# A change to a kernel

A Trainium2 kernel in raw Bass. Each change is traced through the code before it is run; then its result is given, and at the end why.

## The inputs

From the reference program:

~~~python
kernel_name = 'mk_adaln_d1_jaxref_r8_71baa8'
_drawn_inputs = setup_inputs
def setup_inputs(seed: int=0):
    np.random.seed(seed)
    _w = jnp.asarray
    def _L0_attn_setup():
        import jax, jax.numpy as jnp
        import numpy as np
        HIDDEN = 256
        KEY = 256
        EPS = 1e-05
        key = jax.random.key(seed)
        k1, k2, k3 = jax.random.split(key, 3)
        B, S = (4, 256)
        x = jax.random.normal(k1, (B, S, HIDDEN), dtype=jnp.float32)
        bq = 1.0 / np.sqrt(HIDDEN)
        qkv = jax.random.uniform(k2, (HIDDEN, KEY * 3), minval=-bq, maxval=bq, dtype=jnp.float32)
        bo = 1.0 / np.sqrt(KEY)
        o_proj = jax.random.uniform(k3, (KEY, HIDDEN), minval=-bo, maxval=bo, dtype=jnp.float32)
        gamma = jnp.ones((HIDDEN,), dtype=jnp.float32)
        beta = jnp.zeros((HIDDEN,), dtype=jnp.float32)
        return {'x': x, 'qkv': qkv, 'o_proj': o_proj, 'gamma': gamma, 'beta': beta}
    _L0_attn_in = _L0_attn_setup()
    def _L0_ffn_setup():
        import jax, jax.numpy as jnp
        import numpy as np
        TOP_K = 4
        key = jax.random.key(seed)
        ks = jax.random.split(key, 8)
        B, S, D, E, H, HS = (2, 256, 256, 16, 128, 512)
        scaled = lambda k, shape, fan: jax.random.normal(k, shape, jnp.float32) * fan ** (-0.5)
        return {'x': jax.random.normal(ks[0], (B, S, D), jnp.float32), 'w_router': scaled(ks[1], (D, E), D), 'we1': scaled(ks[2], (E, D, H), D), 'we3': scaled(ks[3], (E, D, H), D), 'we2': scaled(ks[4], (E, H, D), H), 'ws1': scaled(ks[5], (D, HS), D), 'ws3': scaled(ks[6], (D, HS), D), 'ws2': scaled(ks[7], (HS, D), HS)}
    _L0_ffn_in = _L0_ffn_setup()
    _L0_c = _w((lambda *s: np.random.randn(*s).astype(np.float32) * 0.05)(2, 256))
    _L0_wmod = _w((lambda *s: np.random.randn(*s).astype(np.float32) * 0.05)(256, 6 * 256) * 256 ** (-0.5))
    _d = {'L0_attn_x': _L0_attn_in['x'], 'L0_attn_qkv': _L0_attn_in['qkv'], 'L0_attn_o_proj': _L0_attn_in['o_proj'], 'L0_attn_gamma': _L0_attn_in['gamma'], 'L0_attn_beta': _L0_attn_in['beta'], 'L0_ffn_w_router': _L0_ffn_in['w_router'], 'L0_ffn_we1': _L0_ffn_in['we1'], 'L0_ffn_we3': _L0_ffn_in['we3'], 'L0_ffn_we2': _L0_ffn_in['we2'], 'L0_ffn_ws1': _L0_ffn_in['ws1'], 'L0_ffn_ws3': _L0_ffn_in['ws3'], 'L0_ffn_ws2': _L0_ffn_in['ws2'], 'L0_c': _L0_c, 'L0_wmod': _L0_wmod}
    _x0 = _d['L0_attn_x']
    _d['L0_attn_x'] = jax.random.normal(jax.random.fold_in(jax.random.key(seed), 1), (2, 1024, 256), dtype=_x0.dtype)
    del _x0
    return _d
def setup_inputs(seed=0):
    import zlib
    import numpy as np
    out = dict(_drawn_inputs(seed))
    spreads = {'L0_attn_gamma': (1.0, 0.6), 'L0_attn_beta': (0.0, 0.8)}
    factors = {'L0_attn_qkv': 5.127,
     'L0_attn_o_proj': 5.288,
     'L0_ffn_w_router': 3.585,
     'L0_ffn_we1': 3.366,
     'L0_ffn_we3': 3.273,
     'L0_ffn_we2': 3.227,
     'L0_ffn_ws1': 7.321,
     'L0_ffn_ws3': 6.899,
     'L0_ffn_ws2': 6.845}
    for name, (base, spread) in spreads.items():
        noise = np.random.default_rng([zlib.crc32(name.encode()), seed]).standard_normal(out[name].shape)
        drawn = base * np.exp(spread * noise) if base else spread * noise
        out[name] = jnp.asarray(drawn.astype(out[name].dtype))
    for name, factor in factors.items():
        out[name] = (out[name] * factor).astype(out[name].dtype)
    return out
~~~

## The kernel

This version passes the check below. Parts that the changes do not touch are left out, as marked.

~~~python
from contextlib import ExitStack
import concourse.bass as bass
from concourse import mybir
F32 = mybir.dt.float32
F32R = mybir.dt.float32r
I32 = mybir.dt.int32
U32 = mybir.dt.uint32
ALU = mybir.AluOpType
ACT = mybir.ActivationFunctionType
AX = mybir.AxisListType
PE_ENGINE, SP_ENGINE, DVE_ENGINE = mybir.EngineType.PE, mybir.EngineType.SP, mybir.EngineType.DVE
P = 128
D = 256
DC = D // P
B, S = 2, 1024
T = B * S
NT = S // P
TILES = B * NT
E = 16
TOPK = 4
# ... lines 21 to 24 left out
TB = 512
NB = T // TB
BT = TB // P
# ... lines 28 to 39 left out
ORDER = (0, 1, 2, 3, 4, 5, 8, 6, 9, 7, 10, 11, 12, 13, 14, 15)
AT = tuple(ORDER.index(tile) for tile in range(TILES))
# ... lines 42 to 51 left out
NTL = (T * TOPK - E) // P + E + 1
NPAIR = NTL // 2
UNITS_SH = NB * SH
RING = 4
# ... lines 56 to 60 left out
def loads_of(n):
    return sum(len(tiles_of(m)) for m in range(n % RING, n + 1, RING))
# ... lines 63 to 65 left out
RINGED = NPAIR - OWN
def own_loads():
    return sum(len(tiles_of(n)) for n in range(RINGED, NPAIR))
OWN_BEHIND = {5 + 3 * m: RINGED + m for m in range(OWN)}
# ... lines 70 to 75 stand in the diff
    return tile if tile < NT + BT else tile - NT - BT
UNITS_OF = [index // BT + 1 for index in (index_of(t) for t in range(TILES))]
UNITS = sum(UNITS_OF)
def units_of(t):
    first, i = sum(UNITS_OF[:t]), index_of(t)
# ... lines 81 to 84 left out
def token_runs():
# ... lines 86 to 90 left out
        else:
            runs.append([t, token, 1])
# ... lines 93 to 99 stand in the diff
def norms_of(s):
    if s < 0:
# ... lines 102 to 115 left out
def adaln_block(nc, x, qkv, o_proj, gamma, beta, w_router, we1, we3, we2, ws1, ws3, ws2, c_in, wmod, out):
# ... lines 117 to 119 left out
    with ctx:
        def sem(name):
            return ctx.enter_context(nc.semaphore(name))
        ORIGIN = (nc.sbuf_base + 31) // 32 * 32
        A, Bq, C, X1, HR = 0, 15360, 32768, 40960, 45056
        MISC = 49664
        free = [MISC]
        def at(name, where, shape, dt=F32):
            return nc.alloc_sbuf_tensor_at(name, list(shape), dt, offset=ORIGIN + 4 * where)
        def sb(name, shape, dt=F32):
            n = 1
            for m in shape[1:]:
                n *= m
            where = free[0]
            free[0] += (n + 7) // 8 * 8
            return at(name, where, shape, dt)
# ... lines 136 to 142 left out
        wmod_sb = at("wmod_sb", A + 2048, [P, DC, 6 * D])
# ... lines 144 to 147 left out
        xf = at("xf", A + 8704, [P, 2, DC, P])
        probs = at("probs", A + 9216, [P, 2, S])
# ... lines 150 to 156 stand in the diff
        w_hi_r = at("w_hi_routed", Bq + 3072, [P, E, WX], F32R)
        act_g = at("act_g", Bq + 15360, [P, 2, TB])
# ... lines 159 to 180 left out
        x1 = at("x1", X1, [P, TILES, D])
        hrow = at("hrow", HR, [P, TILES, ROW])
        hrow_i = hrow[:].bitcast(I32)
        empty = at("empty", HR + (TILES - 1) * ROW, [P, ROW])
        xs = at("xs", HR, [P, RING, 2, ROW])
        xs_own = [at(f"xs_own{n}", where, [P, ROW]) for n, where in enumerate(
# ... lines 187 to 192 stand in the diff
        gate_b = sb("gate_b", [P, B, D])
        ident = sb("ident", [P, P])
        ident_r = sb("ident_r", [P, P], F32R)
# ... lines 196 to 204 stand in the diff
        aside = at("aside", free[0] + 8 * E, [P, 2, NTL])
# ... lines 206 to 212 stand in the diff
        table_out = sb("table_out", [P, 1])
# ... lines 214 to 222 left out
        region = sb("region", [P, E])
# ... lines 224 to 230 stand in the diff
        above = sb("above", [P, BT, E])
# ... lines 232 to 235 left out
        in_group = sb("in_group", [P, E, 1])
# ... lines 237 to 239 left out
        over = at("over", free[0], [P, E, E])
# ... lines 241 to 273 left out
        ps = ctx.enter_context(nc.psum_tensor("ps", [P, 8, BANK], F32))
        X0, Y0, Y1, TR = 4, 6, 7, 6
# ... lines 276 to 281 left out
        LG_AT, RANK_AT, COUNT_AT = D, D + 4 * E, D + 8 * E
        def pv_side(t, at_, n):
            bank = Y1 if t == TILES - 1 else 2 * (t % 2) + 1
            return ps[:, bank, at_:at_ + n]
        s_ld_c, s_ld_cols, s_ld_qkv, s_ld_o, s_ld_wr = (sem(n) for n in (
            "ld_c", "ld_cols", "ld_qkv", "ld_o", "ld_wr"))
        s_ld_wmod = [sem(f"ld_wmod{n}") for n in range(3)]
# ... lines 289 to 296 stand in the diff
            "mod1", "gate_a_raw", "gate_a", "mod_cols", "gate_b_raw"))
        s_gb = sem("gate_b")
        s_table, s_eps = sem("act_table"), sem("eps")
        s_constr, s_wqk_mm, s_wvo_mm, s_wvo_raw, s_wvf = (sem(n) for n in (
            "const_r", "wqk_mm", "wvo_mm", "wvo_raw", "wvo_gated"))
        s_wqk, s_wvo_hi, s_wvo_lo = (sem(n) for n in ("wqk", "wvo_hi", "wvo_lo"))
        tl = {n: sem("t_" + n) for n in (
# ... lines 304 to 308 left out
        s_veps, s_rstd = sem("variance_eps"), sem("inverse_std")
        s_q, s_qhi, s_qlo = (sem(n) for n in ("query_mm", "query_hi", "query_lo"))
# ... lines 311 to 315 left out
        s_rt, s_shifted, s_rexp, s_lg_mm, s_rank_read = (sem(n) for n in (
            "router_chain", "shifted", "router_exp", "last_logits_mm", "rank_read"))
        s_chosen, s_carry, s_rank_mm, s_slots, s_tv, s_places_mm, s_places = (sem(n) for n in (
            "chosen", "carry", "rank_mm", "slots", "tile_values", "places_mm", "places"))
        s_empty, s_regions, s_ones2 = sem("empty_row"), sem("empty_regions"), sem("router_const")
        s_sent = sem("rows_sent")
        s_whi_s, s_wlo_s, s_whi_r, s_wlo_r = (sem(n) for n in (
            "w_hi_shared", "w_lo_shared", "w_hi_routed", "w_lo_routed"))
        s_ab, s_y, s_silu, s_g, s_gated, s_shared = (sem(n) for n in (
            "gate_up_mm", "down_mm", "silu", "g", "shared_gated", "shared_added"))
        s_xs = [sem(f"xs_loaded{n}") for n in range(RING)]
        s_own, s_kept = sem("own_places_loaded"), sem("ends_kept")
        s_back = [sem(f"y_sent{n}") for n in range(RING)]
        s_rxT, s_rxhi, s_rxlo, s_rgu, s_rsilu, s_rg, s_rgT, s_rghi, s_rglo, s_rdown, s_ry = (sem("r_" + n) for n in (
            "xT", "xhi", "xlo", "gate_up", "silu", "g", "gT", "ghi", "glo", "down", "y"))
        s_yin = [[sem(f"y_in{k}_{b}") for b in range(NB)] for k in (1, 2, 3)]
        s_mark_const, s_marks = sem("mark_const"), sem("marks")
        s_sum, s_scaled, s_done = sem("sums"), sem("rows_scaled"), sem("tiles_done")
        x_t = x.rearrange("b (i p) d -> b i p d", p=P)
        out_t = out.rearrange("b (i p) d -> (b i) p d", p=P)
        def load_routed(eng, first, end, sem_):
            for c in range(DC):
                rows = slice(c * P, (c + 1) * P)
                for w, to in ((we1, w1_at(c)), (we3, w3_at(c))):
                    eng.dma_start(w_raw_r[:, first:end, to:to + H],
                                  w[first:end, rows, :].rearrange("e p h -> p e h")).then_inc(sem_, 16)
            eng.dma_start(w_raw_r[:, first:end, W2:WX], we2[first:end].rearrange("e p d -> p e d")).then_inc(sem_, 16)
        def rows_of(n):
            if n < RINGED:
                return [xs[:, n % RING, i, :] for i in tiles_of(n)]
            return [xs_own[2 * (n - RINGED) + i][:] for i in tiles_of(n)]
        def rows_loaded(eng, n):
            if n < RINGED:
# ... lines 349 to 370 stand in the diff
            def empty_regions(first):
                regions = xg[0:E * CAP, :].rearrange("(e r) w -> r e w", r=CAP)
                sp.dma_start(regions[0:P, first:first + E // 4],
                             empty[:].rearrange("p (e w) -> p e w", e=1).broadcast_to((P, E // 4, ROW))
# ... lines 375 to 383 left out
            sp.wait_ge(s_gb_mm, B)
            sp.wait_ge(s_wvo_mm, 1)
            for c in range(DC):
                rows = slice(c * P, (c + 1) * P)
                sp.dma_start(w_raw_s[:, :, w1_at(c):w1_at(c) + H],
                             ws1[rows, :].rearrange("p (e h) -> p e h", h=H)).then_inc(s_ld_s, 16)
                sp.dma_start(w_raw_s[:, :, w3_at(c):w3_at(c) + H],
                             ws3[rows, :].rearrange("p (e h) -> p e h", h=H)).then_inc(s_ld_s, 16)
# ... lines 392 to 400 left out
            for n, (first, end) in enumerate(LOADS):
# ... lines 402 to 407 left out
                load_routed(sp, first, end, s_ld_w[n])
            sp.wait_ge(s_places, 3)
# ... lines 410 to 416 stand in the diff
                    row = sp.snap(of[i], min_val=0, max_val=XG_ROWS - P)
                    sp.dma_start(rows_of(n)[i], xg[bass.ds(row, P), :]).then_inc(loaded, 16)
            for n in range(RINGED):
                if n % 8 == 0:
                    sp.load(place, places[0:1, 2 * n:2 * n + 16])
                if n == 0:
                    sp.wait_ge(s_sent, 16 * TILES * TOPK)
                if n >= RING:
                    sp.wait_ge(s_rxlo, n - RING + 1)
                load_rows(n, place[2 * (n % 8):2 * (n % 8) + 2], s_xs[n % RING])
                if n in OWN_BEHIND:
                    m = OWN_BEHIND[n]
                    sp.load(own_place, places[0:1, 2 * m:2 * m + 2])
                    if m == RINGED:
                        sp.wait_ge(s_y, UNITS_FIRST)
# ... lines 432 to 440 stand in the diff
            for b in range(NB - 1):
                sp.wait_ge(s_done, b + 1)
                for t in range(b * BT, (b + 1) * BT):
# ... lines 444 to 454 stand in the diff
            nc.gpsimd.memset(ident[:], 1.0).then_inc(s_const, 1)
            nc.gpsimd.memset(mask_raw[:], 0.0).then_inc(s_const, 1)
            nc.gpsimd.memset(minus_half[:], -0.5).then_inc(s_const, 1)
            pool.wait_ge(s_const, 3)
            pool.wait_ge(s_eps, 1)
            nc.gpsimd.affine_select(out=ident[:], in_=ident[:], compare_op=ALU.is_equal, fill=0.0, base=0,
                                    pattern=[[-1, P]], channel_multiplier=1).then_inc(s_const, 1)
            nc.gpsimd.affine_select(out=mask_raw[:], in_=mask_raw[:], compare_op=ALU.is_ge, fill=MASKED,
                                    base=0, pattern=[[-1, P]], channel_multiplier=1).then_inc(s_const, 1)
            nc.gpsimd.memset(empty[:], 0.0).then_inc(s_empty, 1)
            def router_constants():
                nc.gpsimd.memset(ones[:], 1.0).then_inc(s_ones2, 1)
                nc.gpsimd.memset(earlier[:], 1.0).then_inc(s_ones2, 1)
                nc.gpsimd.memset(carry[:], 0.0).then_inc(s_ones2, 1)
# ... lines 469 to 548 left out
            for r in range(RING):
                nc.gpsimd.memset(sent_all[:, :, r:r + 1], 16.0 * loads_of(NPAIR - RING + r)).then_inc(s_mark_const, 1)
            send(TILES * TOPK - sent[0])
            for n in range(NPAIR):
                r = n % RING
                pool.wait_ge(s_ry, n + 1)
# ... lines 555 to 561 stand in the diff
                act.dma_start(wmod_sb[:, :, 2 * n * D:2 * (n + 1) * D],
                              wmod[:, 2 * n * D:2 * (n + 1) * D].rearrange("(c p) n -> p c n", p=P)
                              ).then_inc(s_ld_wmod[n], 16)
            tables = [0]
            def load_table(func):
                act.wait_ge(s_eps, 1)
                if tables[0]:
                    act.wait_ge(s_table, tables[0])
                nc.scalar.activation(table_out[:], eps[:], func).then_inc(s_table, 1)
# ... lines 571 to 578 stand in the diff
            act.wait_ge(s_const, 5)
            nc.scalar.activation(ident_r[:], ident[:], ACT.Copy).then_inc(s_constr, 1)
            nc.scalar.activation(mask_r[:], mask_raw[:], ACT.Copy).then_inc(s_constr, 1)
            act.wait_ge(s_wt_mm, 1)
            nc.scalar.activation(wT_sb[:, 0, :, :], ps[:, 6, :].rearrange("p (k c) -> p k c", k=DC), ACT.Copy
                                 ).then_inc(s_wt_a, 1)
# ... lines 585 to 590 stand in the diff
            def wvo_copy():
                act.wait_ge(s_wvo_mm, 1)
                nc.scalar.activation(wT_sb[:, 2, :, :], ps[:, 7, :].rearrange("p (c d) -> p c d", c=DC), ACT.Copy
                                     ).then_inc(s_wvo_raw, 1)
            def wvo_split(b):
                act.wait_ge(s_wvf, b + 1)
                nc.scalar.activation(wvo_hi[:, b, :, :], wT_sb[:, b, :, :], ACT.Copy).then_inc(s_wvo_hi, 1)
            def gate_a_copy():
                act.wait_ge(s_ga_mm, 2)
                nc.scalar.activation(mod_a[:, 1, 2 * D:3 * D], ps[:, 3, 0:D], ACT.Copy).then_inc(s_ga_raw, 1)
# ... lines 601 to 604 left out
            def split_shared(e):
                act.wait_ge(s_ld_s, 5 * 16)
                act.wait_ge(s_wvo_lo, B)
                nc.scalar.activation(w_hi_s[:, e, 0:W2], w_raw_s[:, e, 0:W2], ACT.Copy).then_inc(s_whi_s, 1)
            def split_routed(e):
                act.wait_ge(s_ld_w[LOAD_OF[e]], 5 * 16)
                done(act, "pv", TILES - 1)
                nc.scalar.activation(w_hi_r[:, e, :], w_raw_r[:, e, :], ACT.Copy).then_inc(s_whi_r, 1)
# ... lines 613 to 656 left out
            for s in range(FIRST, LAST + 1):
# ... lines 658 to 667 left out
                if 0 <= t < TILES:
                    for u, first, n in units_of(t):
# ... lines 670 to 672 left out
                        nc.scalar.activation(pT_hi[:, u % PT_RING, 0:n * P], ps[:, X0 + u % 2, 0:n * P],
                                             ACT.Copy).then_inc(tl["pthi"], 1)
# ... lines 675 to 684 left out
                t = s + 2
# ... lines 686 to 692 stand in the diff
                                                    scale=cols[:, 0, c:c + 1], bias=cols[:, 1, c:c + 1])
# ... lines 694 to 709 left out
                if 0 <= t < TILES:
                    if t in QUERY_FIRST:
                        act.wait_ge(s_q, t)
                        done(act, "scores", t - 2)
                        nc.scalar.activation(q_of(Q_HI, t), ps[:, Y1, D:2 * D], ACT.Copy).then_inc(s_qhi, 1)
# ... lines 715 to 763 left out
            def g_rows_hi(n):
                act.wait_ge(s_rgT, n + 1)
                nc.scalar.activation(gT_hi[:, n % 2].rearrange("p i t -> p (i t)"), ps[:, 2 + n % 2, 0:2 * P],
                                     ACT.Copy).then_inc(s_rghi, 1)
            def silu_rows(n):
                act.wait_ge(s_rgu, n + 1)
                nc.scalar.activation(r_silu[:, n % 2], ps[:, n % 2, :].rearrange("p (i w) -> p i w", i=2)[:, :, 0:H],
                                     ACT.Silu).then_inc(s_rsilu, 1)
# ... lines 772 to 780 stand in the diff
            for n in range(NPAIR + 2):
                if n < NPAIR:
# ... lines 783 to 791 left out
            for n in range(UNITS_FIRST + 1, UNITS_SH):
# ... lines 793 to 805 stand in the diff
                                      ).then_inc(s_wt_d, 1)
            def modulation1(b):
                dve.wait_ge(s_mod1_mm, b + 1)
                nc.vector.tensor_copy(mod_a[:, b, 0:D], ps[:, b, 0:D]).then_inc(s_mod1, 1)
                nc.vector.tensor_scalar(mod_a[:, b, D:2 * D], ps[:, b, D:2 * D], 1.0, None, ALU.add
                                        ).then_inc(s_mod1, 1)
            gates = [0]
            def gate(dst, src, tmp):
                def then(ins):
                    gates[0] += 1
                    ins.then_inc(s_gt, 1)
                then(nc.vector.tensor_scalar(tmp, src, 0.0, 2.0, ALU.is_ge, ALU.mult))
                if src is not dst:
                    then(nc.vector.tensor_scalar(dst, src, -1.0, GATE_FLOOR, ALU.mult, ALU.max))
                    dve.wait_ge(s_gt, gates[0])
                    then(nc.vector.scalar_tensor_tensor(out=dst, in0=src, scalar=GATE_FLOOR, in1=dst, op0=ALU.max,
                                                        op1=ALU.max))
                else:
                    dve.wait_ge(s_gt, gates[0])
                    then(nc.vector.scalar_tensor_tensor(out=dst, in0=dst, scalar=-1.0, in1=dst, op0=ALU.mult,
                                                        op1=ALU.max))
                    dve.wait_ge(s_gt, gates[0])
                    then(nc.vector.tensor_scalar(dst, dst, GATE_FLOOR, None, ALU.max))
                dve.wait_ge(s_gt, gates[0])
                return nc.vector.scalar_tensor_tensor(out=dst, in0=tmp, scalar=-1.0, in1=dst, op0=ALU.add,
                                                      op1=ALU.mult)
            def gate_a(b):
                dst = mod_a[:, b, 2 * D:3 * D]
# ... lines 834 to 894 left out
            def link(ins):
                chain[0] += 1
                ins.then_inc(s_rt, 1)
            def settle():
                dve.wait_ge(s_rt, chain[0])
# ... lines 900 to 910 left out
            def route_choose(g):
# ... lines 912 to 933 left out
                nc.vector.tensor_tensor(chosen[:], chosen[:], above[:], ALU.add).then_inc(s_chosen, 1)
            def route_count(g):
                dve.wait_ge(s_chosen, g + 1)
                link(nc.vector.tensor_tensor_scan(flat(nth), flat(reset_e), flat(chosen), 0.0, ALU.mult, ALU.add))
# ... lines 938 to 944 stand in the diff
                dve.wait_ge(s_rank_mm, g + 1)
                if g < NG - 1:
                    done(dve, "pv", RANKED_AT[g])
                src = ps[:, Y1, RANK_AT:RANK_AT + BT * E] if g == NG - 1 else pv_side(RANKED_AT[g], RANK_AT, BT * E)
# ... lines 949 to 977 left out
            def route_places():
                count, tiles_of, upto, from_, past, own, a1, a2 = (tb[:, n, :] for n in range(8))
# ... lines 980 to 1012 left out
                settle()
                link(nc.vector.tensor_scalar(tv[:, 4:5], tv[:, 4:5], 0.0, None, ALU.max))
                settle()
                link(nc.vector.scalar_tensor_tensor(out=tv[:, 5:6], in0=tv[:, 0:1], scalar=float(CAP), in1=tv[:, 4:5],
# ... lines 1017 to 1033 stand in the diff
                    return ps[first:end, Y0, n * NTL:(n + 1) * NTL]
                dve.wait_ge(s_places_mm, 1)
                for m in range(3):
                    nc.vector.tensor_copy(places[0:1, m * NTL:(m + 1) * NTL], column(m, 0, 1)).then_inc(s_places, 1)
# ... lines 1038 to 1052 left out
            def g_step(n):
                bank, whole = unit(n)
                dve.wait_ge(s_silu, n + 1)
                nc.vector.scalar_tensor_tensor(out=whole, in0=whole, scalar=1.0 / (TOPK + 1), in1=ps[:, bank + 1, :],
                                               op0=ALU.mult, op1=ALU.mult).then_inc(s_g, 1)
# ... lines 1058 to 1078 left out
            def add_place(b, k):
                y = whole(b)
                dve.wait_ge(s_yin[k - 1][b], 32 if k == 1 else 16)
                if k > 1:
                    summed()
                then(nc.vector.tensor_tensor(y[0], y[0], y[k], ALU.add))
# ... lines 1085 to 1117 left out
            def norm1_centred(c):
                done(dve, "stat1", c)
                done(dve, "resid", c - 2)
                done(dve, "xn", c - 2)
                if index_of(c) == 0:
                    dve.wait_ge(s_mod1, 2 * (row_of(c) + 1))
                nc.vector.scalar_tensor_tensor(out=h[:, c % 2, :], in0=x_in[:, c % 4, :],
                                               scalar=mv[:, 0, c % 4, 0:1], in1=mod_a[:, row_of(c), D:2 * D],
                                               op0=ALU.subtract, op1=ALU.mult).then_inc(tl["u"], 1)
            def norm1_scaled(c):
                inverted(dve, 1, c)
                done(dve, "u", c)
                nc.vector.scalar_tensor_tensor(out=h[:, c % 2, :], in0=h[:, c % 2, :],
                                               scalar=rstd[:, 0, c % 4:c % 4 + 1], in1=mod_a[:, row_of(c), 0:D],
                                               op0=ALU.mult, op1=ALU.add).then_inc(tl["h"], 1)
# ... lines 1133 to 1143 stand in the diff
            stats2(0)
            stats_end(2, 0, "shift2")
            norm1_centred(1)
# ... lines 1147 to 1300 left out
            def g_rows(n):
# ... lines 1302 to 1306 left out
                for i in tiles_of(n):
                    nc.vector.scalar_tensor_tensor(out=r_g[:, n % 2, i, :], in0=r_silu[:, n % 2, i, :],
                                                   scalar=ends[:, n, i, 1:2],
                                                   in1=ps[:, n % 2, i * D + H:(i + 1) * D], op0=ALU.mult,
                                                   op1=ALU.mult).then_inc(s_rg, 1)
            g_step(UNITS_FIRST)
# ... lines 1313 to 1318 stand in the diff
                    x_lo_rows(1)
                if n + 2 < NPAIR:
# ... lines 1321 to 1328 stand in the diff
            add_place(1, 2)
            add_place(2, 2)
            add_place(0, 3)
# ... lines 1332 to 1346 left out
        def _(pe):
            def split3(dst, w, x_, first, last):
                nc.tensor.matmul(dst, w[0], x_[0], start=first, stop=False)
                nc.tensor.matmul(dst, w[0], x_[1], start=False, stop=False)
# ... lines 1351 to 1368 stand in the diff
                    for c in range(DC):
# ... lines 1370 to 1375 stand in the diff
                for k in range(DC):
# ... lines 1377 to 1381 left out
            pe.wait_ge(s_wt_a, 2)
            pe.wait_ge(s_ld_o, 16)
            for c in range(DC):
                for k in range(DC):
                    last = nc.tensor.matmul(ps[:, 7, c * D:(c + 1) * D], wT_sb[:, 2, k, c * P:(c + 1) * P],
# ... lines 1387 to 1393 stand in the diff
            def modulation2():
                pe.wait_ge(s_ld_wmod[2], 16)
                for half in range(2):
                    for m in range(DC):
                        n0 = (3 + half) * D + m * P
# ... lines 1399 to 1427 left out
            def rank(g, to):
# ... lines 1429 to 1432 left out
                by_tile = to.rearrange("p (t e) -> p t e", e=E)
                nc.tensor.matmul(to, earlier[:], chosen[:].rearrange("p t e -> p (t e)"), start=True, stop=False)
                for t in range(BT - 1):
# ... lines 1436 to 1446 stand in the diff
                    last = nc.tensor.matmul(ps[:, Y0, n * NTL:(n + 1) * NTL], tv[:, what:what + 1].broadcast_to((P, P)),
                                            ident[:, 0:NTL], start=True, stop=True)
                last.then_inc(s_places_mm, 1)
            def gate_up(n):
# ... lines 1451 to 1456 left out
                first = unit(n)[0]
# ... lines 1458 to 1465 left out
            def down(n, tiles=range(BT)):
                b, e = divmod(n, SH)
                pe.wait_ge(s_g, n + 1)
                for j in tiles:
# ... lines 1470 to 1472 left out
                    tok = slice(j * P, (j + 1) * P)
                    last = nc.tensor.matmul(to, unit(n)[1][:, tok], w_raw_s[:, e, W2:WX],
                                            start=(e == 0 and b < NB - 1 and j % 2 == 0), stop=(e == SH - 1),
                                            skip_group_check=True)
# ... lines 1477 to 1483 stand in the diff
                                     skip_group_check=True)
            for s in range(FIRST, LAST + 1):
                if s == -1:
                    modulation1()
# ... lines 1488 to 1505 left out
                if 0 <= t < TILES:
# ... lines 1507 to 1517 left out
                    for first in range(0, i + 1, BT):
                        end = min(first + BT, i + 1)
                        dst = ps[:, 2 * (t % 2) + first // BT, :]
# ... lines 1521 to 1547 left out
                if 0 <= t < TILES:
# ... lines 1549 to 1551 left out
                    def values(bank):
                        done(pe, "xlo", t)
                        if index_of(t) == 0:
                            pe.wait_ge(s_wvo_lo, row_of(t) + 1)
                        for c in range(DC):
                            last = split3(ps[:, bank, 0:D], [m[:, c, :] for m in mine],
                                          (wvo_hi[:, row_of(t), c, :], wvo_lo[:, row_of(t), c, :]), c == 0, c == DC - 1)
                        return last
# ... lines 1560 to 1688 left out
            for n in range(NPAIR + 2):
# ... lines 1690 to 1697 left out
                if 0 <= n - 1 < NPAIR:
                    g_back(n - 1)
                if 0 <= n - 2:
                    rows_down(n - 2, of[n - 2])
# ... lines 1702 to 1708 stand in the diff
            down(UNITS_FIRST + 1)
            gate_up(UNITS_FIRST + 3)
            place_sum(3, False)
# ... lines 1712 to 1734 left out
~~~

## The check

Each version is built for the chip and then run in the instruction-level simulator with its race detector on. The run must end, and the outputs must be finite and agree with the reference within bounds. A version can fail by a data race, a semaphore race, a deadlock, NaN or inf, wrong values, a read of memory that it has not written, or a refusal by the build. The simulator fills memory that was never written with NaN and refuses most reads of bytes that still belong to an earlier tile.

## Change 1, to the kernel above

~~~diff
--- before.py
+++ after.py
@@ -70,6 +70,14 @@
 def kept(n):
     return sum(len(tiles_of(m)) for m in range(n + 1))
 TAIL = 3
+NG = TILES // BT
+GROUP_OF = [max(AT[b * BT:(b + 1) * BT]) // BT for b in range(NB)]
+ENDS = TOPK + NG - 1
+def end_of_place(k, b):
+    if k < TOPK - 1 or GROUP_OF[b] == NG - 1:
+        return k
+    return TOPK + GROUP_OF[b]
+ADDED_AHEAD = {NPAIR - 3: NB - 1, NPAIR - 2: 0, NPAIR - 1: 1}
 def slot_of(tile):
     if tile < NT:
         return tile
@@ -93,7 +101,6 @@
     return runs
 TOKEN_RUNS = token_runs()
 ROUTER_CONSTANTS = 10 + len(TOKEN_RUNS)
-NG = TILES // BT
 SENDS = {9: 4, 10: 4, 11: 4, 12: 4, 13: 4, 14: 4, 15: 4, 16: 4}
 RANKED_AT = (7, 11, 15)
 RESIDUAL_BY_VECTOR = 12
@@ -150,7 +157,8 @@
         mod_a = at("mod_a", A + 11264, [P, B, 3 * D])
         SCR = A + 13824
         gate_tmp = at("gate_tmp", SCR, [P, B, D])
-        silu_b = at("silu_b", SCR + 512, [P, B, DC, P])
+        rows_c = at("rows_c", SCR + 512, [B * DC, P])
+        rows_gb = at("rows_gb", SCR + 640, [2 * DC, P])
         mask_raw = at("mask_raw", SCR + 1280, [P, P])
         RP = A + 12800
         rpool = at("rpool", RP, [P, Bq + 17408 - RP], F32R)
@@ -187,6 +195,7 @@
             (C + 2560, C + 6144, C + 6144 + ROW, C + 6144 + 2 * ROW,
              *range(Bq + 15360, Bq + 15360 + 7 * ROW, ROW)))]
         y_sb = at("y_sb", HR + RING * 2 * ROW, [P, RING, 2, D])
+        y_own = at("y_own", HR, [P, RING, 2, D])
         y_in = [at(f"y_in{k}", where, [P, TILES, D]) for k, where in enumerate(
             (A + 6144, A + 6144 + TILES * D, Bq + 3072, Bq + 3072 + TILES * D))]
         mod_cols = sb("mod_cols", [P, B, 2, DC])
@@ -196,9 +205,10 @@
         MARKS = free[0]
         mask_r = sb("mask_r", [P, P], F32R)
         first_of = at("first_of", MARKS, [P, 1, NPAIR])
-        sent_all = at("sent_all", MARKS + 40, [P, TOPK, RING])
-        passed = at("passed", MARKS + 56, [P, TOPK, RING])
-        marks = at("marks", MARKS + 72, [P, TOPK, RING], I32)
+        sent_all = at("sent_all", MARKS + 40, [P, 1, RING])
+        passed = at("passed", MARKS + 48, [P, ENDS, RING])
+        marks = at("marks", MARKS + 80, [P, ENDS, RING], I32)
+        last_tile = at("last_tile", MARKS + 112, [P, ENDS, 1])
         earlier = sb("earlier", [P, P])
         ones = sb("ones", [P, P])
         tb = at("tb", free[0], [P, 8, E])
@@ -206,7 +216,7 @@
         dest = aside[:, 1, :].bitcast(I32)
         h2f = sb("h2f", [P, 2, DC, P])
         wr = sb("wr", [P, DC, E])
-        cols = sb("cols", [P, 4, DC])
+        cols = sb("cols", [P, 2, DC])
         silu_c = sb("silu_c", [P, B, DC])
         minus_half = sb("minus_half", [P, 1])
         eps = sb("eps", [P, 1])
@@ -224,7 +234,7 @@
         steps = sb("steps", [P, E])
         lane = sb("lane", [P, 1])
         slot_u = sb("slot_u", [P, TILES, TOPK], I32)
-        carry = sb("carry", [P, 2, E])
+        carry = sb("carry", [P, NG + 1, E])
         lg = sb("lg", [P, 2, BT, E])
         top8 = sb("top8", [P, BT, 8])
         ends = at("ends", free[0], [P, NPAIR, 2, 2])
@@ -289,8 +299,8 @@
         s_ld_s, s_ld_w = sem("ld_w_shared"), [sem(f"ld_w{n}") for n in range(len(LOADS))]
         s_x = [sem(f"x_loaded{n}") for n in range(4)]
         s_out = sem("out_stored")
-        s_const, s_ones, s_siluc, s_silub, s_gt, s_wt_mm, s_wt_a, s_wt_d = (sem(n) for n in (
-            "const", "ones", "siluc", "silub", "gate_chain", "wT_mm", "wT_act", "wT_dve"))
+        s_const, s_turned, s_siluc, s_gamma_beta, s_gt, s_wt_mm, s_wt_a, s_wt_d = (sem(n) for n in (
+            "const", "rows_turned", "siluc", "gamma_beta", "gate_chain", "wT_mm", "wT_act", "wT_dve"))
         s_mod1_mm, s_ga_mm, s_cols_mm, s_gb_mm = (sem(n) for n in (
             "mod1_mm", "gate_a_mm", "mod_cols_mm", "gate_b_mm"))
         s_mod1, s_ga_raw, s_ga, s_cols, s_gb_raw = (sem(n) for n in (
@@ -349,22 +359,25 @@
                 eng.wait_ge(s_xs[n % RING], 16 * loads_of(n))
             else:
                 eng.wait_ge(s_own, 16 * own_loads())
+        def y_of(n):
+            if n < NPAIR - RING:
+                return y_sb[:, n % RING]
+            return y_own[:, n - (NPAIR - RING)]
         def whole(b):
             return [m[:, b * BT:(b + 1) * BT, :] for m in y_in]
         block = ctx.enter_context(nc.Block())
         @block.sync
         def _(sp):
-            with nc.allow_non_contiguous_dma(reason="small column loads"):
-                sp.dma_start(cols[:, 2:2 + B, :], c_in.rearrange("b (c p) -> p b c", p=P)).then_inc(s_ld_c, 16)
+            sp.dma_start(rows_c[:], c_in.rearrange("b (c p) -> (b c) p", p=P)).then_inc(s_ld_c, 16)
             def token_tile(t):
                 done(sp, "resid", t - 4)
                 sp.dma_start(x_in[:, t % 4, :], x_t[row_of(t), index_of(t)]).then_inc(s_x[t % 4], 16)
+            token_tile(0)
             sp.dma_start(qkv_sb[:], qkv.rearrange("(c p) n -> p c n", p=P)).then_inc(s_ld_qkv, 16)
-            token_tile(0)
-            with nc.allow_non_contiguous_dma(reason="small column loads"):
-                sp.dma_start(cols[:, 0, :], gamma.rearrange("(c p) -> p c", p=P)).then_inc(s_ld_cols, 16)
-                sp.dma_start(cols[:, 1, :], beta.rearrange("(c p) -> p c", p=P)).then_inc(s_ld_cols, 16)
-            for t in range(1, 4):
+            token_tile(1)
+            sp.dma_start(rows_gb[0:DC, :], gamma.rearrange("(c p) -> c p", p=P)).then_inc(s_ld_cols, 16)
+            sp.dma_start(rows_gb[DC:2 * DC, :], beta.rearrange("(c p) -> c p", p=P)).then_inc(s_ld_cols, 16)
+            for t in range(2, 4):
                 token_tile(t)
             with nc.allow_non_contiguous_dma(reason="short rows"):
                 sp.dma_start(wr[:], w_router.rearrange("(c p) e -> p c e", p=P)).then_inc(s_ld_wr, 16)
@@ -410,7 +423,7 @@
             place = [nc.alloc_register(SP_ENGINE, f"place{n}") for n in range(16)]
             sp.wait_ge(s_marks, 1)
             counts = [[sp.value_load(marks[0:1, k, r:r + 1], min_val=32, max_val=16 * loads_of(NPAIR - RING + r))
-                       for r in range(RING)] for k in range(TOPK)]
+                       for r in range(RING)] for k in range(ENDS)]
             own_place = [nc.alloc_register(SP_ENGINE, f"own_place{n}") for n in range(2)]
             def load_rows(n, of, loaded):
                 for i in tiles_of(n):
@@ -432,9 +445,10 @@
                         sp.wait_ge(s_shared, UNITS_FIRST // SH)
                     load_rows(m, own_place, s_own)
             for k in range(TOPK):
-                for r in range(RING):
-                    sp.wait_ge(s_back[r], counts[k][r])
-                for b in (3, 0, 1, 2):
+                for b in (3, 0, 1, 2) if k < TOPK - 1 else range(NB):
+                    if b == 3 or k == TOPK - 1:
+                        for r in range(RING):
+                            sp.wait_ge(s_back[r], counts[end_of_place(k, b)][r])
                     first = (1 + k) * T + b * TB
                     sp.dma_start(whole(b)[k], yb[first:first + TB, :].rearrange("(p t) d -> p t d", t=BT)
                                  ).then_inc(s_yin[max(k, 1) - 1][b], 16)
@@ -444,11 +458,11 @@
                     sp.dma_start(out_t[t], x1[:, t, :]).then_inc(s_out, 16)
             for i in range(2):
                 sp.wait_ge(s_done, NB + i)
-                for t in range((2 * NB - 2 + i) * BT // 2, (2 * NB - 1 + i) * BT // 2):
-                    sp.dma_start(out_t[t], x1[:, t, :]).then_inc(s_out, 16)
+                two = slice((2 * NB - 2 + i) * BT // 2, (2 * NB - 1 + i) * BT // 2)
+                sp.dma_start(out_t[two].rearrange("t p d -> p t d"), x1[:, two, :]).then_inc(s_out, 16)
             for r in range(RING):
                 sp.wait_ge(s_back[r], 16 * loads_of(NPAIR - RING + r))
-            sp.wait_ge(s_out, 16 * TILES)
+            sp.wait_ge(s_out, 16 * (TILES - 2))
         @block.gpsimd
         def _(pool):
             nc.gpsimd.memset(eps[:], EPS).then_inc(s_eps, 1)
@@ -555,7 +569,7 @@
                 for i in tiles_of(n):
                     nc.gpsimd.indirect_dma_start(
                         out=yb, out_offset=bass.IndirectOffsetOnAxis(ap=dest[:, 2 * n + i:2 * n + i + 1].bitcast(U32), axis=0),
-                        in_=y_sb[:, r, i, :], in_offset=None).then_inc(s_back[r], 16)
+                        in_=y_of(n)[:, i, :], in_offset=None).then_inc(s_back[r], 16)
         @block.scalar
         def _(act):
             def load_modulation(n):
@@ -571,8 +585,9 @@
                 tables[0] += 1
             load_modulation(0)
             load_table(ACT.Silu)
-            act.wait_ge(s_ld_c, 16)
-            nc.scalar.activation(silu_c[:], cols[:, 2:4, :], ACT.Silu).then_inc(s_siluc, 1)
+            act.wait_ge(s_turned, 1)
+            nc.scalar.activation(silu_c[:], ps[:, 3, D:D + B * DC].rearrange("p (b c) -> p b c", b=B), ACT.Silu
+                                 ).then_inc(s_siluc, 1)
             act.dma_start(o_sb[:], o_proj.rearrange("(c p) n -> p c n", p=P)).then_inc(s_ld_o, 16)
             load_modulation(1)
             load_modulation(2)
@@ -585,6 +600,9 @@
             act.wait_ge(s_wt_mm, 3)
             nc.scalar.activation(wT_sb[:, 2, :, :], ps[:, 5, :].rearrange("p (k c) -> p k c", k=DC), ACT.Copy
                                  ).then_inc(s_wt_a, 1)
+            act.wait_ge(s_turned, 2)
+            nc.scalar.activation(cols[:], ps[:, 3, D + B * DC:D + B * DC + 2 * DC].rearrange("p (w c) -> p w c", w=2),
+                                 ACT.Copy).then_inc(s_gamma_beta, 1)
             act.wait_ge(s_wqk_mm, 1)
             nc.scalar.activation(wqk[:], ps[:, 6, :].rearrange("p (c d) -> p c d", c=DC), ACT.Copy,
                                  scale=D ** -0.5).then_inc(s_wqk, 1)
@@ -686,7 +704,7 @@
                 if 0 <= t < TILES:
                     done(act, "xT", t)
                     if t == 0:
-                        act.wait_ge(s_ld_cols, 32)
+                        act.wait_ge(s_gamma_beta, 1)
                     done(act, "xlo", t - 2)
                     for c in range(DC):
                         last = nc.scalar.activation(xf[:, t % 2, c, :], ps[:, Y0, c * P:(c + 1) * P], ACT.Identity,
@@ -772,9 +790,9 @@
             def y_rows(n):
                 r = n % RING
                 act.wait_ge(s_rdown, n + 1)
-                if n >= RING:
+                if RING <= n < NPAIR - RING:
                     act.wait_ge(s_back[r], 16 * loads_of(n - RING))
-                nc.scalar.activation(y_sb[:, r].rearrange("p i d -> p (i d)"), ps[:, 4 + n % 2, :], ACT.Copy
+                nc.scalar.activation(y_of(n).rearrange("p i d -> p (i d)"), ps[:, 4 + n % 2, :], ACT.Copy
                                      ).then_inc(s_ry, 1)
             silu_step(UNITS_FIRST)
             x_hi(0)
@@ -793,13 +811,6 @@
                 silu_step(n)
         @block.vector
         def _(dve):
-            nc.vector.memset(silu_b[:], 1.0).then_inc(s_ones, 1)
-            dve.wait_ge(s_ones, 1)
-            dve.wait_ge(s_siluc, 1)
-            for b in range(B):
-                for c in range(DC):
-                    nc.vector.tensor_scalar(silu_b[:, b, c, :], silu_b[:, b, c, :], silu_c[:, b, c:c + 1], None,
-                                            ALU.mult).then_inc(s_silub, 1)
             def wT_copy():
                 dve.wait_ge(s_wt_mm, 2)
                 nc.vector.tensor_copy(wT_sb[:, 1, :, :], ps[:, 7, :].rearrange("p (k c) -> p k c", k=DC)
@@ -938,7 +949,7 @@
                 link(nc.vector.tensor_reduce(in_group[:], chosen[:].rearrange("p t e -> p e t"), AX.X, ALU.add))
                 settle()
                 link(nc.vector.tensor_tensor(picked[:], nth[:], chosen[:], ALU.mult))
-                nc.vector.tensor_tensor(carry[:, (g + 1) % 2, :], carry[:, g % 2, :], in_group[:, :, 0], ALU.add
+                nc.vector.tensor_tensor(carry[:, g + 1, :], carry[:, g, :], in_group[:, :, 0], ALU.add
                                         ).then_inc(s_carry, 1)
                 dve.wait_ge(s_carry, g + 1)
             def rank_read(g):
@@ -1017,17 +1028,31 @@
                                                     op0=ALU.mult, op1=ALU.add))
                 nc.vector.tensor_tensor(tv[:, 8:9], tv[:, 3:4], tv[:, 4:5], ALU.subtract).then_inc(s_tv, 1)
             def route_marks():
-                last = tb[:, 2, E - TOPK:E].rearrange("p (k n) -> p k n", n=1)
+                so_far = ps[:, Y1, COUNT_AT + E:COUNT_AT + E + NG - 1].rearrange("p (g m) -> p g m", m=1)
+                begun_of = over[:, 0:NG - 1, :]
+                link(nc.vector.tensor_tensor(begun_of, so_far.broadcast_to((P, NG - 1, E)),
+                                             steps[:].rearrange("p (g m) -> p g m", g=1).broadcast_to((P, NG - 1, E)),
+                                             ALU.is_gt))
+                link(nc.vector.tensor_copy(last_tile[:, 0:TOPK, 0], tb[:, 2, E - TOPK:E]))
+                settle()
+                link(nc.vector.tensor_reduce(last_tile[:, TOPK:ENDS, :], begun_of, AX.X, ALU.add))
+                settle()
+                link(nc.vector.tensor_scalar(last_tile[:, TOPK:ENDS, 0], last_tile[:, TOPK:ENDS, 0],
+                                             tb[:, 3, E - 1:E], None, ALU.add))
+                settle()
                 dve.wait_ge(s_mark_const, 1 + RING)
-                begun = over[:].rearrange("p a b -> p (a b)")[:, 0:TOPK * NPAIR]
-                link(nc.vector.tensor_tensor(begun.rearrange("p (k n) -> p k n", k=TOPK),
-                                             last.broadcast_to((P, TOPK, NPAIR)),
-                                             first_of[:].broadcast_to((P, TOPK, NPAIR)), ALU.is_gt))
-                settle()
-                link(nc.vector.tensor_reduce(passed[:], begun.rearrange("p (k r n) -> p k r n", k=TOPK, r=RING), AX.X,
-                                             ALU.add))
-                settle()
-                nc.vector.scalar_tensor_tensor(out=marks[:], in0=passed[:], scalar=32.0, in1=sent_all[:],
+                for first, end in ((0, TOPK), (TOPK, ENDS)):
+                    n = end - first
+                    begun = over[:].rearrange("p a b -> p (a b)")[:, 0:n * NPAIR]
+                    link(nc.vector.tensor_tensor(begun.rearrange("p (k n) -> p k n", k=n),
+                                                 last_tile[:, first:end, :].broadcast_to((P, n, NPAIR)),
+                                                 first_of[:].broadcast_to((P, n, NPAIR)), ALU.is_gt))
+                    settle()
+                    link(nc.vector.tensor_reduce(passed[:, first:end, :],
+                                                 begun.rearrange("p (k r n) -> p k r n", k=n, r=RING), AX.X, ALU.add))
+                    settle()
+                nc.vector.scalar_tensor_tensor(out=marks[:], in0=passed[:], scalar=32.0,
+                                               in1=sent_all[:].broadcast_to((P, ENDS, RING)),
                                                op0=ALU.mult, op1=ALU.min).then_inc(s_marks, 1)
             def route_tables():
                 def column(n, first=0, end=P):
@@ -1133,11 +1158,11 @@
             def stats2(c):
                 done(dve, "h", c)
                 stats(2, h[:, c % 2, :], c)
-            modulation1(0)
             stats1(0)
             stats_end(1, 0, "u")
+            modulation1(0)
+            norm1_centred(0)
             wT_copy()
-            norm1_centred(0)
             stats1(1)
             norm1_scaled(0)
             stats_end(1, 1, "u")
@@ -1313,6 +1338,8 @@
             x_lo_rows(0)
             shared_out(UNITS_FIRST // SH - 1)
             for n in range(NPAIR + 1):
+                if n in ADDED_AHEAD:
+                    add_place(ADDED_AHEAD[n], 1)
                 if n < NPAIR:
                     g_rows(n)
                 if n == 0:
@@ -1321,8 +1348,6 @@
                     x_lo_rows(n + 2)
                 if 0 <= n - 1:
                     g_rows_lo(n - 1)
-            add_place(0, 1)
-            add_place(1, 1)
             add_place(2, 1)
             add_place(0, 2)
             g_step(UNITS_FIRST + 1)
@@ -1351,18 +1376,24 @@
                 return nc.tensor.matmul(dst, w[1], x_[0], start=False, stop=last)
             def modulation(dst, n0, n1, b):
                 for c in range(DC):
-                    last = nc.tensor.matmul(dst, silu_b[:, b, c, :], wmod_sb[:, c, n0:n1], start=(c == 0),
-                                            stop=(c == DC - 1))
+                    last = nc.tensor.matmul(dst, silu_c[:, b, c:c + 1].broadcast_to((P, P)), wmod_sb[:, c, n0:n1],
+                                            start=(c == 0), stop=(c == DC - 1))
                 return last
-            def turning():
-                pe.wait_ge(s_const, 4)
-                for _ in range(9):
-                    nc.tensor.matmul(ps[:, X0, 0:P], ident[:], ident[:], start=True, stop=True)
-            turning()
-            pe.wait_ge(s_silub, 2)
+            def turning(count):
+                for _ in range(count):
+                    nc.tensor.matmul(ps[:, X0, 0:P], eps[:].broadcast_to((P, P)), eps[:].broadcast_to((P, P)),
+                                     start=True, stop=True)
+            def rows_turned(rows, at_):
+                nc.tensor.transpose(ps[:, 3, D + at_:D + at_ + 4], rows[:], ident[0:4, 0:4]).then_inc(s_turned, 1)
+            pe.wait_ge(s_eps, 1)
+            turning(4)
+            pe.wait_ge(s_const, 4)
+            pe.wait_ge(s_ld_c, 16)
+            rows_turned(rows_c, 0)
+            turning(2)
+            pe.wait_ge(s_siluc, 1)
             pe.wait_ge(s_ld_wmod[0], 16)
             modulation(ps[:, 0, :], 0, 2 * D, 0).then_inc(s_mod1_mm, 1)
-            pe.wait_ge(s_const, 5)
             pe.wait_ge(s_ld_qkv, 16)
             for m, bank in ((0, 6), (1, 7), (2, 5)):
                 for k in range(DC):
@@ -1370,6 +1401,8 @@
                         last = nc.tensor.transpose(ps[:, bank, k * D + c * P:k * D + (c + 1) * P],
                                                    qkv_sb[:, c, m * D + k * P:m * D + (k + 1) * P], ident[:])
                 last.then_inc(s_wt_mm, 1)
+            pe.wait_ge(s_ld_cols, 32)
+            rows_turned(rows_gb, B * DC)
             pe.wait_ge(s_wt_a, 1)
             pe.wait_ge(s_wt_d, 1)
             for c in range(DC):
@@ -1387,7 +1420,6 @@
                                             o_sb[:, k, :], start=(k == 0), stop=(k == DC - 1))
             last.then_inc(s_wvo_mm, 1)
             def modulation1():
-                pe.wait_ge(s_silub, 4)
                 modulation(ps[:, 1, :], 0, 2 * D, 1).then_inc(s_mod1_mm, 1)
             def gate_a():
                 modulation(ps[:, 3, 0:D], 2 * D, 3 * D, 1).then_inc(s_ga_mm, 1)
@@ -1436,11 +1468,13 @@
                     nc.tensor.matmul(by_tile[:, t + 1:, :], ones[:],
                                      chosen[:, t:t + 1, :].broadcast_to((P, BT - 1 - t, E)), start=False, stop=False,
                                      skip_group_check=True)
-                nc.tensor.matmul(by_tile, ones[:], carry[:, g % 2:g % 2 + 1, :].broadcast_to((P, BT, E)),
+                nc.tensor.matmul(by_tile, ones[:], carry[:, g:g + 1, :].broadcast_to((P, BT, E)),
                                  start=False, stop=True).then_inc(s_rank_mm, 1)
             def tile_places():
                 pe.wait_ge(s_carry, NG)
-                nc.tensor.matmul(ps[:, Y1, COUNT_AT:COUNT_AT + E], ones[:], carry[:, NG % 2, :], start=True, stop=True)
+                nc.tensor.matmul(ps[:, Y1, COUNT_AT:COUNT_AT + E], ones[:], carry[:, NG, :], start=True, stop=True)
+                nc.tensor.matmul(ps[:, Y1, COUNT_AT + E:COUNT_AT + E + NG - 1], ones[:],
+                                 carry[:, 1:NG, E - 1:E].rearrange("p g e -> p (g e)"), start=True, stop=True)
             def tile_values():
                 pe.wait_ge(s_tv, 1)
                 for n, what in enumerate((5, 7, 6, 8, 2)):
@@ -1477,7 +1511,10 @@
                 if BT - 1 in tiles or n == UNITS_SH - 1:
                     last.then_inc(s_y, 1)
             def place_sum(k, first):
-                pe.wait_ge(s_yin[max(k, 1) - 1][NB - 1], 32 if k < 2 else 16)
+                if k == 0:
+                    pe.wait_ge(s_sum, list(ADDED_AHEAD.values()).index(NB - 1) + 1)
+                else:
+                    pe.wait_ge(s_yin[k - 1][NB - 1], 16)
                 for j in range(BT):
                     nc.tensor.matmul(ps[:, 4 + j // 2, j % 2 * D:(j % 2 + 1) * D], ident[:],
                                      y_in[k][:, (NB - 1) * BT + j, :], start=(first and j % 2 == 0), stop=False,
@@ -1702,7 +1739,6 @@
             gate_up(UNITS_FIRST + 1)
             pe.wait_ge(s_ry, NPAIR)
             place_sum(0, True)
-            place_sum(1, False)
             place_sum(2, False)
             down(UNITS_FIRST)
             gate_up(UNITS_FIRST + 2)
~~~

### Trace

1. Hunks in order.
 - New `NG`, `GROUP_OF`, `ENDS`, `end_of_place`, `ADDED_AHEAD`; the old `NG` goes.
 - `silu_b` becomes `rows_c`, `rows_gb` (scratch at `SCR`).
 - `y_own` at `HR`.
 - Marks arrays resized over `mask_r`, with `last_tile` added; `cols` is halved; `carry` gets `NG + 1` slots.
 - `s_turned`, `s_gamma_beta` replace `s_ones`, `s_silub`; `y_of` is added.
 - SP: row-shaped loads, new load order, `counts` over `ENDS`, block-wise waits before `yb` loads, last four output tiles stored in two DMAs.
 - Pool: scatter source is `y_of(n)`.
 - ACT: `silu_c` and `cols` come from PSUM bank 3; `y_rows` waits on `s_back` only for `RING <= n < NPAIR - RING`.
 - DVE: `silu_b` block removed, `carry` indices, `route_marks`, start order, `add_place(.., 1)` for blocks 0 and 1 moved into the pair loop.
 - PE: broadcast `silu_c`, `rows_turned`, `tile_places`, `place_sum`.

2. Constants. T = 2048, so NTL = 8176//128 + 17 = 80 and NPAIR = 40. NG = 4, ENDS = 7. `ORDER` gives `AT` maxima 3, 9, 11, 15 for the blocks, so `GROUP_OF` = [0, 2, 2, 3]. For k = 3, blocks 0, 1, 2 use ends 4, 6, 6 and block 3 uses end 3. All are below 7.

3. Start on PE. `rows_c` is [4, 128], and the transpose against `ident[0:4, 0:4]` writes [128, 4] at bank 3, columns 256..259. It follows `wait_ge(s_const, 4)` and `wait_ge(s_ld_c, 16)`. Column order (b c) matches the ACT rearrangement. The second transpose writes 260..263, clearing only has_written bits elsewhere in the bank. Could it collide with ACT reading `silu_c`'s source? PE has already passed `pe.wait_ge(s_siluc, 1)`, which that read posts. `turning(4)` reads `eps` after `s_eps`. The removed `s_silub` waits at 2 and 4 are replaced by that one `s_siluc` wait, since `silu_c` is written whole by one instruction.

4. Does the start deadlock? PE transposes rows_c, ACT makes `silu_c`, PE runs modulation 0 and the three qkv transposes, then `rows_turned(rows_gb, ...)`. ACT does its copies for `s_wt_mm` 1 and 3, then waits `s_turned` 2. PE's next waits are `s_wt_a` 1 and `s_wt_d` 1. DVE reaches `wT_copy` after `modulation1(0)` and `norm1_centred(0)`, which need `s_mod1_mm` 1 and `s_mod1` 2, both available. No cycle. `cols` is read behind `act.wait_ge(s_gamma_beta, 1)`. PE's next bank 3 write is `gate_a`; its call site is left out, so its order after ACT's `cols` read is not visible.

5. Marks. `last_tile` sits at words 112..118 and `marks` at 80..107, within mask_r's 128. `passed` is 48..75. `so_far` lies in bank 7 at columns 400..402, written by the second `tile_places` matmul from `carry[:, 1:NG, E-1:E]`. The DVE compare has one PSUM input and one SBUF input, which is legal. `settle()` separates each reuse of `over`. Could a later PE write to bank 7 meet that read? The routed row loads lie behind `sp.wait_ge(s_marks, 1)`; the shared units' banks are in left-out lines.

6. `carry`: Pool clears all five slots, rank g reads slot g, DVE writes slot g + 1. Final use is slot 4. Consistent.

7. `y_own` memory. `HR` to `MISC` is 4608 words for 16 rows, so ROW is at most 288. `y_own` takes 4·2·256 = 2048 words from `HR`, over the `xs` ring. `xs_own` has 11 entries at two per pair, so OWN can be about 6 and RINGED 34. The last ring reads are then for pair 33, while `y_own` is first written by `y_rows(36)` after `s_rdown` 37. PE's transposes of pair 33 precede that in its queue, so the overlay looks ordered.

8. `s_back`, with the removed wait. Each scatter does `.then_inc(s_back[r], 16)` after only `pool.wait_ge(s_ry, n + 1)`; no wait on `s_back` stands on Pool there. For ring 0, a middle trip n = 20 has ACT waiting for `s_back[0]` at 16·loads_of(16) = 160 before it writes, so pair 20 cannot be scattered until pairs 0..16 are back. At n = 32 the wait is 16·loads_of(28) = 256. At n = 36 the condition `RING <= n < 36` is false, so there is no wait: `y_rows(36)` posts `s_ry` and Pool issues pair 36's two scatters while pair 32's may still be in flight on `s_back[0]`.

9. Does any wait then ask for a value between those pairs? The final wait, 16·loads_of(36) = 320 for ring 0, is the whole sum and safe. The SP waits use `marks` = min(32·passed, sent_all), where `passed` counts the ring's pairs whose first tile lies below `last_tile`. Sixteen experts holding 8192 rows fill about 72 tiles when the partial tiles average one half. With a last tile of 72, pairs 0..35 have begun if `first_of` is 2n (its fill is left out), so `passed` = 9 and the wait is 288 on every ring. With 74 tiles, ring 0 wants 320 but rings 1 to 3 still want 288. The end of place 2, somewhere near 67, asks 288 on rings 0 and 1.

10. So `sp.wait_ge(s_back[r], counts[...])` at 288 is meant for pairs r..32+r. Pair 36+r can already be posting. The Trainium skill's DMA page says a DMA's 16 increments come from engines that finish independently, and that with two DMAs in flight on one semaphore a wait may pass on the later one's early completions. Pool's queue order does not order the increments of these DMAs on `s_back[r]`. Thus 288 can be met by 256 plus a mixture of pair 32+r and pair 36+r.

11. Is there another order between the two? Pair 36's scatter depends on `s_ry` 37, from ACT following `s_rdown` 37, from PE. None of these waits for `s_back` of pair 32. `ADDED_AHEAD` makes DVE wait at n = 37 for `s_yin[0][3]` at 32, but places 0 and 1 end near tile 63, giving counts of at most 256. That fixes nothing for pair 32. Before the change ACT's wait of 288 at n = 36 supplied exactly this order, so the finding stands. A premature pass would also read `yb` rows beside the scatter still writing them.

12. Remaining places. `ADDED_AHEAD` at n = 37 needs tiles up to expert 13, while pairs through 36 (tile 73) can come back; no stall for ordinary counts. `place_sum(0)` waits `s_sum` 1, the first sum being `add_place(3, 1)`, which covers the dropped `place_sum(1)`. Stores: 12 single DMAs plus 2 double ones are 14, matching `16 * (TILES - 2)`. The early k = 3 loads for blocks 0..2 cover words of `w_hi_r` belonging to experts 8..13 if WX is 512, finished by then.

13. Weighing. The start, the marks arithmetic and the sums hold on the printed lines, with two bank orders unseen. The fault met first is `s_back[r]`: two pairs in flight with an SP wait at the intermediate 288. The forecast is a semaphore race; the chief uncertainty is whether the detector orders completions of one Pool queue and whether the run's counts ask for 288, which a total near 72 makes likely.

Verdict before the run: it fails with a semaphore race (chance of passing: 24 in 100).

### Result

The version failed with a semaphore race.

~~~text
SemaphoreRace: Pool (I-1946) increments semaphore 219:y_sent0 from 288 to 304 and is not ordered after SP (I-1115)'s wait for it >= 288, which can be met by Pool (I-1918) (incremented it to 272), Pool (I-1921) (incremented it to 288) and also by Pool (I-1921) (incremented it to 288) and this update: on hardware the wait may pass after either.
~~~

## Trying a fix

Steps 8 to 11 found it. On `y_sent0`, Pool I-1918 and I-1921 are pair 32's scatters (272, 288). The update to 304 is pair 36's first, and SP I-1115 waits for 288. Pool must wait for pair `n - RING` before scattering the last four, leaving ACT free.

~~~diff
--- before.py
+++ after.py
@@ -567,4 +567,6 @@
                 r = n % RING
                 pool.wait_ge(s_ry, n + 1)
+                if n >= NPAIR - RING:
+                    pool.wait_ge(s_back[r], 16 * loads_of(n - RING))
                 for i in tiles_of(n):
                     nc.gpsimd.indirect_dma_start(
~~~

For pairs 36 to 39, Pool now waits for 288 on the pair's own semaphore, so the later increments follow all those that SP's 288 counts. Earlier pairs keep ACT's wait. The scatters waited for are already issued, so no cycle forms. ACT still fills `y_own` without waiting. What remains is a hidden fault in the tail: the early place 3 loads, the `y_own` overlay, or `place_sum(0)` after `s_sum`. The printed lines order these, so passing is likely. Chance of passing: 85 in 100.

The patched version passed the check.

The pass confirms that the new Pool wait suffices in the simulator; the patched version was not run on a chip. The patch cures the fault and gives up only the overlap of scatters four pairs apart. "Pool must wait" is too strong: ACT's old wait at n = 36..39 would also do, but would hold the `y_own` writes. "The printed lines order these" overstates: the `y_own` and place 3 order partly rested on left-out lines.

## Why change 1 failed

The deciding rule is from the Trainium skill's DMA page: with two DMAs in flight on one semaphore, a wait can pass early on the later one's increments. Before the change, ACT waited for 16·`loads_of(n - RING)` before it posted `s_ry` for pairs 36..39, so their scatters came after the counted ones. A chip could be harmed: SP could load `yb` rows before pair 32's scatter lands (not run).

The trace in hindsight. The forecast was right, and by the right cause: steps 8, 10 and 11 name the dropped wait, ring, pairs and threshold.

Step 7, "OWN can be about 6 and RINGED 34": 11 `xs_own` entries hold five full pairs and one tile more, so 6 and 34 need a pair of one tile. That suits `NTL`: at most (T * TOPK - E) // P + E = 79 of its 80 tiles can be used. `tiles_of` and `OWN` are left out; with 5 and 35, pair 34's transposes would still precede.

Step 12, "pairs through 36 (tile 73) can come back": at n = 37 `add_place` stands before `g_rows_lo(36)`, so likely only pairs through 35, tile 71.

The first message settles that a wait at 288 on ring 0 occurs and that Pool queue order does not excuse it. The pass of the patched version shows no second fault that the check can see. Step 4's `gate_a` order, step 5's later bank 7 writes and step 9's `first_of` rested on left-out lines.

Step 12, "experts 8..13 if WX is 512": the printed lines give 768. `load_routed` puts four blocks of H = 128 columns and the 256 columns of `we2` in each expert's row, and `w_hi_r` has 12288 words for 16 experts before `act_g`. Blocks 0..2 of `y_in[3]` then cover words of experts 5..9, which come earlier still, so the step's conclusion is not weakened.

To carry over. When new buffers make a buffer-reuse wait look unnecessary, check whether that wait also kept two DMAs on one semaphore from being in flight together while any wait asks for an intermediate count.
